# A change to a kernel

A Trainium2 kernel in Tile for eight cores. Each change is traced through the code before it is run; then its result is given, and at the end why.

## The inputs

From the reference program:

~~~python
kernel_name = 'mk_conv_preact_d2_conv_nchw768_32eb48'
~~~

The reference program's inputs, by name, type and shape, before any split over the cores:

~~~text
x: bfloat16 [2, 768, 64, 64]
L0_conv_in_proj_w: bfloat16 [1536, 768]
L0_conv_conv_w: bfloat16 [1536, 1, 3, 3]
L0_conv_conv_b: bfloat16 [1536]
L0_conv_x_proj_w: bfloat16 [56, 1536]
L0_conv_dt_w: bfloat16 [1, 1536, 48]
L0_conv_dt_b: bfloat16 [1, 1536]
L0_conv_A_log: bfloat16 [1, 1536, 4]
L0_conv_D_param: bfloat16 [1, 1536]
L0_conv_ln_g: bfloat16 [1536]
L0_conv_ln_b: bfloat16 [1536]
L0_conv_out_proj_w: bfloat16 [768, 1536]
L1_conv_W_qkv: bfloat16 [768, 768]
L1_conv_W_out: bfloat16 [768, 768]
L1_conv_temp: bfloat16 [12, 1]
~~~

## The kernel

This version passes the check below.

~~~python
import concourse.bass as bass
import concourse.tile as tile
from concourse import mybir
from contextlib import ExitStack
BF = mybir.dt.bfloat16
F32 = mybir.dt.float32
AF = mybir.ActivationFunctionType
ALU = mybir.AluOpType
AX = mybir.AxisListType
ET = mybir.EngineType
G8 = [list(range(8))]
H = 512
HALVES = [[0], [1, 2], [3, 4], [5, 6], [7]]
TU = [len(h) * H for h in HALVES]
NU = len(TU)
BASE = [sum(TU[:k]) for k in range(NU)]
TO = [t // 8 for t in TU]
OFF = [b // 8 for b in BASE]
LA = 2
def input_shard_spec():
    q = ("core_b", "hbm")
    return {
        "L0_conv_in_proj_w": (q, None),
        "L0_conv_conv_w": (q, None, None, None),
        "L0_conv_conv_b": (q,),
        "L0_conv_x_proj_w": (None, q),
        "L0_conv_dt_w": (None, q, None),
        "L0_conv_dt_b": (None, q),
        "L0_conv_A_log": (None, q, None),
        "L0_conv_D_param": (None, q),
    }
def kernel(tc: tile.TileContext, ins: dict, outs: list) -> None:
    with tc.manual_schedule(engines={ET.PE, ET.Activation, ET.DVE, ET.Pool, ET.SP}):
        body(tc, ins, outs)
def body(tc, ins, outs):
    nc = tc.nc
    PE, V, S, P, SY = nc.tensor, nc.vector, nc.scalar, nc.gpsimd, nc.sync
    x = ins["x"].rearrange("b c h w -> b c (h w)")
    out = outs[0].rearrange("b c h w -> b c (h w)")
    def gather(dst, src, repeat, kind="repeat"):
        with tc.collective(replica_groups=G8, shared_outs=[dst], sems=1) as cc:
            (recv,) = cc.sems
            inc = cc.remote_dma_broadcast_einops(dst, src, remote_sem=recv, **{kind: repeat})
            cc.wait_inc(recv, inc, acquire=[dst])
    es = ExitStack()
    cst = es.enter_context(tc.tile_pool(name="cst", bufs=1))
    wrk = es.enter_context(tc.tile_pool(name="wrk", bufs=2))
    drm = es.enter_context(tc.tile_pool(name="drm", bufs=2, space=bass.MemoryType.DRAM))
    pp = es.enter_context(tc.psum_pool(name="pp", bufs=2))
    def psum(tag, shape=(128, H), dtype=F32):
        return pp.tile(list(shape), dtype, name=tag, tag=tag, bufs={"cv": 3, "ms": 1}.get(tag, 2))
    pid_sy = SY.snap(SY.partition_id())
    bsy = SY.snap(pid_sy // 4)
    inw = wrk.tile([128, 3, 768], BF, name="inw", tag="u")
    xt = [wrk.tile([128, 6, H], BF, name="xt0", tag="u"),
          wrk.tile([128, 6, H], BF, name="xt1", tag="yb", bufs=1)]
    xk = x.rearrange("b (k p) l -> b p k l", p=128)
    for h in range(2):
        for b in range(2):
            SY.dma_start(out=xt[b][:, 3 * h:3 * h + 3], in_=xk[b, :, 3 * h:3 * h + 3, bass.ds(pid_sy * H, H)])
    def small(shape, src, name, dtype=BF):
        t = cst.tile(shape, dtype, name=name)
        S.dma_start(out=t[:], in_=src)
        return t
    with nc.allow_non_contiguous_dma("small parameter loads"):
        cw_b = small([128, 3, 9], ins["L0_conv_conv_w"].rearrange("(j p) o a b -> p j (o a b)", p=128), "cw_b")
        cb_b = small([128, 3], ins["L0_conv_conv_b"].rearrange("(j p) -> p j", p=128), "cb_b")
        xpw = small([56, 384], ins["L0_conv_x_proj_w"][:, :], "xpw")
        dtw = small([128, 3, 48], ins["L0_conv_dt_w"].rearrange("o (j p) r -> p (o j) r", p=128), "dtw")
        dtb_b = small([128, 3], ins["L0_conv_dt_b"].rearrange("o (j p) -> p (o j)", p=128), "dtb_b")
        al_b = small([128, 3, 4], ins["L0_conv_A_log"].rearrange("o (j p) n -> p (o j) n", p=128), "al_b")
        dp_b = small([128, 3], ins["L0_conv_D_param"].rearrange("o (j p) -> p (o j)", p=128), "dp_b")
        tp_b = small([128, 12], ins["L1_conv_temp"].rearrange("h o -> (h o)").partition_broadcast(128), "tp_b")
    SY.dma_start(out=inw[:], in_=ins["L0_conv_in_proj_w"].rearrange("(j p) c -> p j c", p=128))
    xc = {}
    def load_x(c):
        xc[c] = wrk.tile([128, 6, H], BF, name="xc")
        SY.dma_start(out=xc[c][:], in_=xk[bass.ds(bsy, 1), :, :, c * H:(c + 1) * H].rearrange("b p k l -> p (b k) l"))
    load_x(0)
    load_x(1)
    pid_v = V.partition_id()
    bv = V.snap(pid_v // 4)
    pid_t = PE.partition_id()
    bt4 = PE.snap((pid_t // 4) * 4)
    ident = cst.tile([128, 128], BF, name="ident")
    identf = cst.tile([128, 128], F32, name="identf")
    for t in (ident, identf):
        P.memset(t[:], 1.0)
        P.affine_select(out=t[:], in_=t[:], compare_op=ALU.is_equal, fill=0.0, base=0,
                        pattern=[[-1, 128]], channel_multiplier=1)
    def band(shape, pattern, cm, width, val, name, dtype=F32, pool=None):
        t = pool[0].tile(shape, dtype, name=name, **pool[1]) if pool else cst.tile(shape, dtype, name=name)
        P.memset(t[:], val)
        P.affine_select(out=t[:], in_=t[:], compare_op=ALU.is_ge, fill=0.0, base=0,
                        pattern=pattern, channel_multiplier=cm)
        P.affine_select(out=t[:], in_=t[:], compare_op=ALU.is_ge, fill=0.0, base=width - 1,
                        pattern=[[-a, n] for a, n in pattern], channel_multiplier=-cm)
        return t
    eg = band([128, 6, 32], [[128, 6], [-24, 32]], 1, 24, 1.0 / 192.0, "eg")
    egt = band([32, 768], [[1, 768]], -24, 24, 1.0, "egt")
    ones_b = cst.tile([128, 1], BF, name="ones_b")
    P.memset(ones_b[:], 1.0)
    nhalf = cst.tile([128, 4], F32, name="nhalf")
    P.memset(nhalf[:], -0.5)
    def group_affine(mva, n, name):
        st = cst.tile([128, 6, n, 2], F32, name=name + "_s")
        V.tensor_reduce(st[:].rearrange("p k b s -> p (k b s)"), mva[:].rearrange("p r f -> p f r"), AX.X, ALU.add)
        g_ps = psum("ms", [32, n, 2])
        for k in range(6):
            PE.matmul(g_ps[:], eg[:, k, :], st[:, k], start=(k == 0), stop=(k == 5))
        g = cst.tile([32, n, 2], F32, name=name + "_g")
        V.tensor_copy(g[:], g_ps[:])
        v = cst.tile([32, n], F32, name=name + "_v")
        V.tensor_tensor(v[:], g[:, :, 0], g[:, :, 0], ALU.mult)
        V.tensor_tensor(v[:], g[:, :, 1], v[:], ALU.subtract)
        V.tensor_scalar(v[:], v[:], 0.0, 1e-5, ALU.max, ALU.add)
        r = cst.tile([32, n, 2], F32, name=name + "_r")
        P.tensor_tensor(r[:, :, 0], v[:], nhalf[0:32, 0:n], ALU.pow)
        V.scalar_tensor_tensor(r[:, :, 1], g[:, :, 0], -1.0, r[:, :, 0], ALU.mult, ALU.mult)
        o_ps = psum("ms", [128, 6, n, 2])
        for k in range(6):
            PE.matmul(o_ps[:, k], egt[:, k * 128:(k + 1) * 128], r[:], start=True, stop=True)
        o = cst.tile([128, 6, n, 2], F32, name=name + "_o")
        V.tensor_copy(o[:], o_ps[:])
        return o
    def square_mean(mv, n):
        tmp = wrk.tile([128, 12], F32, name="mtmp")
        V.tensor_tensor(tmp[:, 0:n], mv[:, :, 0], mv[:, :, 0], ALU.mult)
        V.tensor_tensor(mv[:, :, 1], mv[:, :, 1], tmp[:, 0:n], ALU.add)
    mv = cst.tile([128, 12, 2], F32, name="mv")
    nd = 8
    scr = wrk.tile([128, H], BF, name="scr", tag="db", bufs=3)
    for i in range(nd, 12):
        k, b = divmod(i, 2)
        S.activation(scr[:], xt[b][:, k], AF.Copy, scale=1.0 / H, accum_out=mv[:, i, 0:1])
        S.activation(scr[:], xt[b][:, k], AF.Square, scale=float(H) ** -0.5, accum_out=mv[:, i, 1:2])
    bs = cst.tile([128, 8, 6], F32, name="bs")
    for i in range(nd):
        k, b = divmod(i, 2)
        V.bn_stats(bs[:, i], xt[b][:, k])
        V.bn_aggr(mv[:, i], bs[:, i])
    square_mean(mv[:, 0:nd], nd)
    mva = cst.tile([128, 8, 24], F32, name="mva")
    gather(mva[:], mv[:].rearrange("p k s -> p (k s)"), "R p f -> S p R f")
    inT = wrk.tile([128, 6, 384], BF, name="inT", tag="de")
    for k in range(6):
        tp = psum("ya", [128, 384], BF)
        for j in range(3):
            PE.transpose(tp[:, j * 128:(j + 1) * 128], inw[:, j, k * 128:(k + 1) * 128], ident[:])
        S.copy(inT[:, k], tp[:])
    def to_f32(t, shape, name):
        o = cst.tile(shape, F32, name=name)
        V.tensor_copy(o[:], t[:])
        return o
    cw = to_f32(cw_b, [128, 3, 9], "cw")
    cb = to_f32(cb_b, [128, 3], "cb")
    dtb = to_f32(dtb_b, [128, 3], "dtb")
    dp = to_f32(dp_b, [128, 3], "dp")
    dg = cst.tile([128, 3, 9, 128], BF, name="dg")
    dD = cst.tile([128, 3, 128], BF, name="dD")
    for j in range(3):
        for t in range(9):
            V.tensor_scalar(dg[:, j, t], ident[:], cw[:, j, t:t + 1], None, ALU.mult)
    xpT = cst.tile([128, 3, 56], BF, name="xpT")
    dtT = cst.tile([48, 384], BF, name="dtT")
    tp = psum("ya", [128, 3, 56], BF)
    for j in range(3):
        PE.transpose(tp[:, j], xpw[:, j * 128:(j + 1) * 128], ident[0:56, 0:56])
    S.copy(xpT[:], tp[:])
    tp = psum("ya", [48, 384], BF)
    for j in range(3):
        PE.transpose(tp[:, j * 128:(j + 1) * 128], dtw[:, j], ident[:])
    S.copy(dtT[:], tp[:])
    ga1 = group_affine(mva, 2, "g1")
    own = cst.tile([128, 6, 1, 2], F32, name="own")
    V.tensor_copy(own[:], ga1[:, :, bass.ds(bv, 1), :])
    inS = cst.tile([128, 6, 384], BF, name="inS")
    for k in range(6):
        V.tensor_scalar(inS[:, k], inT[:, k], own[:, k, 0, 0:1], None, ALU.mult)
    tb = cst.tile([128, 6], BF, name="tb")
    V.tensor_copy(tb[:], own[:, :, 0, 1])
    ib = cst.tile([128, 3], F32, name="ib")
    def in_bias():
        ps = psum("ms", [128, 3])
        for j in range(3):
            for k in range(6):
                PE.matmul(ps[:, j:j + 1], inT[:, k, j * 128:(j + 1) * 128], tb[:, k:k + 1], start=(k == 0), stop=(k == 5))
        V.tensor_copy(ib[:], ps[:])
    A = cst.tile([128, 3, 4], F32, name="A")
    xp, u, xd, dgx, de, Bc, xs = {}, {}, {}, {}, {}, {}, {}
    unit_of = {i: (k, n) for k in range(NU) for n, i in enumerate(HALVES[k])}
    def in_proj(i, j):
        if j == 0:
            xp[i] = wrk.tile([128, 3, 10, 66], BF, name="xp")
            P.memset(xp[i][:, :, :, 0:66:65], 0.0)
            if i == 0:
                P.memset(xp[i][:, :, 0, :], 0.0)
            if i == 7:
                P.memset(xp[i][:, :, 9, :], 0.0)
        ps = psum("mm")
        for k in range(6):
            PE.matmul(ps[:], inS[:, k, j * 128:(j + 1) * 128], xc[i][:, k], start=(k == 0), stop=(k == 5))
        if i == 0 and j == 0:
            in_bias()
        S.activation(xp[i][:, j, 1:9, 1:65], ps[:].rearrange("p (a b) -> p a b", b=64),
                     AF.Identity, bias=ib[:, j:j + 1])
        if j == 2:
            if i > 0:
                P.tensor_copy(xp[i - 1][:, :, 9, 1:65], xp[i][:, :, 1, 1:65])
                P.tensor_copy(xp[i][:, :, 0, 1:65], xp[i - 1][:, :, 8, 1:65])
            if i + 2 < 8:
                load_x(i + 2)
    cvp = {}
    def conv(i, j):
        k, s = unit_of[i]
        if j == 0 and s == 0:
            u[k] = wrk.tile([128, 3, TU[k]], BF, name="u")
        ps = cvp[j] = psum("cv")
        for t in range(9):
            dy, dx = divmod(t, 3)
            PE.matmul(ps[:].rearrange("p (a b) -> p a b", b=64), dg[:, j, t],
                      xp[i][:, j, dy:dy + 8, dx:dx + 64], start=(t == 0), stop=(t == 8))
        if j == 2:
            for jj in range(3):
                S.activation(u[k][:, jj, s * H:(s + 1) * H], cvp[jj][:], AF.Silu, bias=cb[:, jj:jj + 1])
    def xproj(i):
        k, s = unit_of[i]
        ps = psum("ms", [56, H])
        for j in range(3):
            PE.matmul(ps[:], xpT[:, j], u[k][:, j, s * H:(s + 1) * H], start=(j == 0), stop=(j == 2))
        xd[i] = wrk.tile([56, H], BF, name="xd")
        S.copy(xd[i][:], ps[:])
        dgx[i] = wrk.tile([56, 8, H], BF, name="dgx", bufs=1)
        gather(dgx[i][:], xd[i][:], "R p f -> S p R f")
    def xsum(i):
        k, s = unit_of[i]
        if s == 0:
            Bc[k] = [wrk.tile([128, TU[k]], BF, name="Bc%d" % n) for n in range(8)]
        xs[i] = wrk.tile([56, H], BF, name="xs")
        ps = psum("ms", [56, H])
        for r in range(4):
            PE.matmul(ps[:], ident[0:56, 0:56], dgx[i][:, bass.ds(bt4 + r, 1), :].rearrange("p o f -> p (o f)"),
                      start=(r == 0), stop=(r == 3))
        S.copy(xs[i][:], ps[:])
        bcd = drm.tile([8, H], BF, name="bcd")
        SY.dma_start(out=bcd[:], in_=xs[i][48:56, :])
        for n in (0, 4, 1, 5, 2, 6, 3, 7):
            SY.dma_start(out=Bc[k][n][:, s * H:(s + 1) * H], in_=bcd[n, :].partition_broadcast(128))
    def dtproj(i):
        k, s = unit_of[i]
        if s == 0:
            de[k] = wrk.tile([128, 3, TU[k]], BF, name="de")
        ps = [psum("cv") for _ in range(3)]
        for j in range(3):
            PE.matmul(ps[j][:], dtT[:, j * 128:(j + 1) * 128], xs[i][0:48, :], start=True, stop=True)
        for j in range(3):
            S.activation(de[k][:, j, s * H:(s + 1) * H], ps[j][:], AF.Softplus, bias=dtb[:, j:j + 1])
    hs = cst.tile([128, 12], F32, name="hs")
    V.memset(hs[:], 0.0)
    steps = [(k, j, n) for k in range(NU) for j in range(3) for n in range(4)]
    NS = len(steps)
    dA, db, hh, gg, dus, ya, yb, yr = {}, {}, {}, {}, {}, {}, {}, {}
    def ahead(s):
        k, j, n = steps[s]
        t = TU[k]
        if n == 0:
            dus[j] = wrk.tile([128, t], BF, name="du")
            V.tensor_tensor(dus[j][:], de[k][:, j], u[k][:, j], ALU.mult)
        dA[s] = wrk.tile([128, t], F32, name="dA", bufs=3)
        S.activation(dA[s][:], de[k][:, j], AF.Exp, scale=A[:, j, n:n + 1])
        db[s] = wrk.tile([128, t], BF, name="db", bufs=3)
        P.tensor_tensor(db[s][:], dus[j][:], Bc[k][n][:], ALU.mult)
    def scan(s):
        k, j, n = steps[s]
        hh[s] = wrk.tile([128, TU[k]], BF, name="hh", bufs=3)
        V.tensor_tensor_scan(hh[s][:], dA[s][:], db[s][:], hs[:, 4 * j + n:4 * j + n + 1], ALU.mult, ALU.add)
    def cmul(s):
        k, j, n = steps[s]
        t = TU[k]
        gg[s] = wrk.tile([128, t], BF, name="g", bufs=3)
        V.tensor_tensor(gg[s][:], hh[s][:], Bc[k][4 + n][:], ALU.mult)
        P.tensor_copy(hs[:, 4 * j + n:4 * j + n + 1], hh[s][:, t - 1:t])
    def yacc(s):
        k, j, n = steps[s]
        hv = range(TU[k] // H)
        if n == 0:
            if j == 0:
                yb[k] = wrk.tile([128, 8, 3, TO[k]], BF, name="yb", bufs=1)
            ya[j] = [psum("ya") for _ in hv]
            for h in hv:
                PE.matmul(ya[j][h][:], dD[:, j], u[k][:, j, h * H:(h + 1) * H], start=True, stop=False)
        for h in hv:
            PE.matmul(ya[j][h][:], ident[:], gg[s][:, h * H:(h + 1) * H], start=False, stop=(n == 3))
        if n == 3:
            r = H // TO[k]
            for h in hv:
                S.copy(yb[k][:, r * h:r * h + r, j, :], ya[j][h][:].rearrange("p (s t) -> p s t", t=TO[k]))
            if j == 2:
                yr[k] = wrk.tile([128, 8, 3, TO[k]], BF, name="yr", bufs=1)
                gather(yr[k][:], yb[k][:], "R p S c f -> S p R c f", "rearrange")
    xr = cst.tile([128, 6, 2, 512], BF, name="xr")
    owT = cst.tile([128, 12, 768], BF, name="owT")
    wb = cst.tile([128, 6], F32, name="wb")
    stg = {}
    def ow_load():
        gb = wrk.tile([128, 2, 1536], BF, name="gbc", tag="yr", bufs=1)
        stg["g"], stg["b"] = gb[:, 0], gb[:, 1]
        SY.dma_start(out=stg["g"], in_=ins["L0_conv_ln_g"][:].partition_broadcast(128))
        SY.dma_start(out=stg["b"], in_=ins["L0_conv_ln_b"][:].partition_broadcast(128))
    def ow_nat(m):
        stg[m] = wrk.tile([128, 1536], BF, name="nat", tag="dA", bufs=3)
        SY.dma_start(out=stg[m][:], in_=ins["L0_conv_out_proj_w"][m * 128:(m + 1) * 128, :])
    def ow_prep(m):
        nat = stg[m]
        pr = wrk.tile([128, 1536], BF, name="owp", tag="sq", bufs=1)
        P.tensor_tensor(pr[:], nat[:], stg["b"], ALU.mult)
        S.activation(pr[:], pr[:], AF.Copy, accum_out=wb[:, m:m + 1])
        sm = wrk.tile([128, 1], F32, name="owm")
        V.scalar_tensor_tensor(nat[:], nat[:], 1.0, stg["g"], ALU.mult, ALU.mult, accum_out=sm[:])
        V.tensor_scalar(sm[:], sm[:], -1.0 / 1536.0, None, ALU.mult)
        V.tensor_scalar(nat[:], nat[:], sm[:], None, ALU.add)
        for a, b in ((0, 8), (8, 12)):
            tp = psum("ya", [128, b - a, 128], BF)
            for k in range(a, b):
                PE.transpose(tp[:, k - a], nat[:, k * 128:(k + 1) * 128], ident[:])
            S.copy(owT[:, a:b, m * 128:(m + 1) * 128], tp[:])
    def xr_load(k):
        for b in range(2):
            SY.dma_start(out=xr[:, :, b, OFF[k]:OFF[k] + TO[k]], in_=xk[b, :, :, bass.ds(pid_sy * TO[k] + BASE[k], TO[k])])
    bs2 = cst.tile([128, 6, 2, NU, 6], F32, name="bs2")
    op = {}
    def op_sq(k, part):
        if part == 0:
            op["sq"] = wrk.tile([128, 8, 3, TO[k]], BF, name="sq", bufs=1)
        a, b = 2 * part, 2 * part + 2
        P.tensor_tensor(op["sq"][:, a:b], yr[k][:, a:b], yr[k][:, a:b], ALU.mult)
    def yview(t, b, d, n):
        return t.rearrange("p (b q) j t -> p b q j t", b=2)[:, b, d // 3, d % 3, :]
    def op_stats(k):
        n = TO[k]
        ps = psum("ms", [128, 2, 2])
        for b in range(2):
            for s, src in ((0, yr[k]), (1, op["sq"])):
                for d in range(12):
                    PE.matmul(ps[0:n, b, s:s + 1], yview(src[:], b, d, n), ones_b[:], start=(d == 0), stop=(d == 11))
        sm = wrk.tile([128, 2, 2], F32, name="sm")
        V.tensor_scalar(sm[0:n], ps[0:n], 1.0 / 1536.0, None, ALU.mult)
        vv = wrk.tile([128, 2], F32, name="vv")
        V.tensor_tensor(vv[0:n], sm[0:n, :, 0], sm[0:n, :, 0], ALU.mult)
        V.tensor_tensor(vv[0:n], sm[0:n, :, 1], vv[0:n], ALU.subtract)
        V.tensor_scalar(vv[0:n], vv[0:n], 0.0, 1e-5, ALU.max, ALU.add)
        op["rs"] = wrk.tile([128, 2], F32, name="rs")
        P.tensor_tensor(op["rs"][0:n], vv[0:n], nhalf[0:n, 0:2], ALU.pow)
    def op_bcast(k):
        n = TO[k]
        ps = psum("ms", [128, 2, n])
        for b in range(2):
            rt = wrk.tile([128, 128], F32, name="rt")
            V.tensor_scalar(rt[0:n], identf[0:n], 0.0, op["rs"][0:n, b:b + 1], ALU.mult, ALU.add)
            PE.matmul(ps[:, b], rt[0:n], identf[0:n, 0:n], start=True, stop=True)
        op["rb"] = wrk.tile([128, 1, 2, n], F32, name="rb", bufs=1)
        V.tensor_copy(op["rb"][:, 0], ps[:])
    def op_mm(k, m2):
        n = TO[k]
        y = yr[k][:].rearrange("p (b q) j t -> p b q j t", b=2)
        ps = psum("mm", [128, 2, 2, n])
        for mi in range(2):
            m = 2 * m2 + mi
            for d in range(12):
                PE.matmul(ps[:, mi], owT[:, d, m * 128:(m + 1) * 128], y[:, :, d // 3, d % 3, :],
                          start=(d == 0), stop=(d == 11))
        z = wrk.tile([128, 2, 2, n], BF, name="z")
        V.tensor_tensor(z[:], ps[:], op["rb"][:].broadcast_to([128, 2, 2, n]), ALU.mult)
        for mi in range(2):
            m = 2 * m2 + mi
            xs_ = xr[:, m, :, OFF[k]:OFF[k] + n]
            V.scalar_tensor_tensor(xs_, z[:, mi], wb[:, m:m + 1], xs_, ALU.add, ALU.add)
            for b in range(2):
                V.bn_stats(bs2[:, m, b, k], xr[:, m, b, OFF[k]:OFF[k] + n])
    late = {}
    def late_weights(name, m):
        if m == 0:
            tags = {"L1_conv_W_qkv": ("xc", "xc"), "L1_conv_W_out": ("u", "de")}[name]
            late[name] = [wrk.tile([128, 3, 768], BF, name=name + str(h), tag=tags[h]) for h in range(2)]
        nat = wrk.tile([128, 768], BF, name="nat2", tag="xp")
        SY.dma_start(out=nat[:], in_=ins[name][m * 128:(m + 1) * 128, :])
        tp = psum("mm", [128, 6, 128], BF)
        for k in range(6):
            PE.transpose(tp[:, k], nat[:, k * 128:(k + 1) * 128], ident[:])
        for h in range(2):
            S.copy(late[name][h][:, :, m * 128:(m + 1) * 128], tp[:, 3 * h:3 * h + 3])
    def lw(name, k, m):
        return late[name][k // 3][:, k % 3, m * 128:(m + 1) * 128]
    W1, W2 = "L1_conv_W_qkv", "L1_conv_W_out"
    S.activation(A[:], al_b[:], AF.Exp)
    V.tensor_scalar(A[:], A[:], -1.0, None, ALU.mult)
    for j in range(3):
        in_proj(0, j)
    ow_load()
    for m in range(3):
        ow_nat(m)
    for j in range(3):
        in_proj(1, j)
    for j in range(3):
        conv(0, j)
    for j in range(3):
        V.tensor_scalar(dD[:, j], ident[:], dp[:, j:j + 1], None, ALU.mult)
    xproj(0)
    for m in range(3):
        ow_prep(m)
        ow_nat(m + 3)
    xsum(0)
    dtproj(0)
    for m in range(3, 6):
        ow_prep(m)
    def IP(i, *js):
        return [lambda j=j: in_proj(i, j) for j in js]
    def CV(i, *js):
        return [lambda j=j: conv(i, j) for j in js]
    def F(fn, *a):
        return [lambda: fn(*a)]
    plan = {}
    def at(k, j, n, fns):
        plan.setdefault((k, 4 * j + n), []).extend(fns)
    for k in range(NU - 1):
        nxt = HALVES[k + 1]
        a = nxt[0]
        if a < 7:
            at(k, 0, 0, IP(a + 1, 0, 1))
            at(k, 0, 1, IP(a + 1, 2) + CV(a, 0))
            at(k, 0, 2, CV(a, 1, 2))
            at(k, 0, 3, F(xproj, a))
        else:
            at(k, 0, 0, CV(a, 0))
            at(k, 0, 1, CV(a, 1))
            at(k, 0, 2, CV(a, 2) + F(xproj, a))
        if len(nxt) == 2:
            b = nxt[1]
            if b < 7:
                at(k, 0, 3, IP(b + 1, 0))
                at(k, 1, 0, IP(b + 1, 1, 2))
            at(k, 1, 0, CV(b, 0))
            at(k, 1, 1, CV(b, 1, 2))
            at(k, 1, 2, F(xproj, b))
            at(k, 1, 2, F(xsum, a))
            at(k, 2, 0, F(xsum, b))
            at(k, 2, 1, F(dtproj, a) + F(dtproj, b))
        else:
            at(k, 1, 1, F(xsum, a))
            at(k, 1, 2, F(dtproj, a))
    for k in range(1, NU):
        o = k - 1
        for p_ in range(4):
            at(k, 1, p_ - 1 if p_ else 0, F(op_sq, o, p_))
        at(k, 1, 3, F(op_stats, o))
        at(k, 2, 0, F(op_bcast, o))
        at(k, 2, 1, F(op_mm, o, 0))
        at(k, 2, 2, F(op_mm, o, 1))
        at(k, 2, 3, F(op_mm, o, 2))
    for k in range(NU):
        at(min(k + 1, 3), 0, 0 if k < 4 else 1, F(xr_load, k))
    for m in range(6):
        at(4, 0, m // 2, F(late_weights, W1, m))
        at(4, 1, m // 2, F(late_weights, W2, m))
    for s in range(LA):
        ahead(s)
    for s in range(NS + 2):
        if s < NS:
            k, j, n = steps[s]
            if s + LA < NS and steps[s + LA][0] == k:
                ahead(s + LA)
            scan(s)
        if 0 <= s - 1 < NS:
            cmul(s - 1)
        if s < NS:
            for fn in plan.get((k, 4 * j + n), ()):
                fn()
            if s + LA < NS and steps[s + LA][0] != k:
                ahead(s + LA)
        if 0 <= s - 2:
            yacc(s - 2)
    o = NU - 1
    for p_ in range(4):
        op_sq(o, p_)
    op_stats(o)
    op_bcast(o)
    for m2 in range(3):
        op_mm(o, m2)
    hsel = band([12, 768], [[1, 768]], -64, 64, 1.0, "hsel", pool=(wrk, dict(tag="u")))
    hselb = cst.tile([12, 768], BF, name="hselb")
    P.tensor_copy(hselb[:], hsel[:])
    hmask = band([128, 6, 12], [[128, 6], [-64, 12]], 1, 64, 1.0, "hmask")
    mv2 = cst.tile([128, 12, 2], F32, name="mv2")
    for k in range(6):
        for b in range(2):
            V.bn_aggr(mv2[:, 2 * k + b], bs2[:, k, b].rearrange("p c s -> p (c s)"))
    square_mean(mv2[:], 12)
    mva2 = cst.tile([128, 8, 24], F32, name="mva2")
    gather(mva2[:], mv2[:].rearrange("p k s -> p (k s)"), "R p f -> S p R f")
    ga2 = group_affine(mva2, 2, "g2")
    def trio(b, name, tags):
        t = [wrk.tile([128, 2, H], BF, name="%s%d%d" % (name, b, i), tag=tags[i],
                      **({"bufs": 3} if tags[i] in ("g", "hh", "db") else {})) for i in range(3)]
        return [t[k // 2][:, k % 2] for k in range(6)]
    def single(b, name, tag):
        t = wrk.tile([128, 6, H], BF, name="%s%d" % (name, b), tag=tag, bufs=1)
        return [t[:, k] for k in range(6)]
    B = [dict(), dict()]
    for b in range(2):
        B[b]["x1"] = [xr[:, k, b] for k in range(6)]
    B[0].update(xn=single(0, "xn", "yr"), w=single(0, "w", "yb"), w2=single(0, "w2", "sq"), wp=trio(0, "wp", ("Bc0", "Bc1", "Bc2")))
    B[1].update(xn=single(1, "xn", "dgx"), w=trio(1, "w", ("Bc3", "Bc4", "Bc5")), w2=trio(1, "w2", ("Bc6", "Bc7", "hh")),
                wp=trio(1, "wp", ("g", "g", "g")))
    def sb_norm(b):
        for k in range(6):
            V.tensor_scalar(B[b]["xn"][k], B[b]["x1"][k], ga2[:, k, b, 0:1], ga2[:, k, b, 1:2], ALU.mult, ALU.add)
        B[b]["nsq"] = cst.tile([128, 6], F32, name="nsq%d" % b)
    def sb_qkv(b, m):
        ps = psum("mm")
        for k in range(6):
            PE.matmul(ps[:], lw(W1, k, m), B[b]["xn"][k], start=(k == 0), stop=(k == 5))
        S.activation(B[b]["w2"][m], ps[:], AF.Square, accum_out=B[b]["nsq"][:, m:m + 1])
        V.tensor_copy(B[b]["w"][m], ps[:])
    def sb_norms_exchange(b):
        B[b]["nsa"] = cst.tile([128, 8, 6], F32, name="nsa%d" % b)
        gather(B[b]["nsa"][:], B[b]["nsq"][:], "R p f -> S p R f")
    def sb_pi(b):
        inv = wrk.tile([128, 6], F32, name="inv")
        V.tensor_reduce(inv[:], B[b]["nsa"][:].rearrange("p r f -> p f r"), AX.X, ALU.add)
        V.tensor_scalar(inv[:], inv[:], 1e-24, None, ALU.max)
        V.reciprocal(inv[:], inv[:])
        sel = wrk.tile([128, 6, 12], BF, name="sel")
        for k in range(6):
            V.scalar_tensor_tensor(sel[:, k], hmask[:, k], inv[:, k:k + 1], tp_b[:], ALU.mult, ALU.mult)
        lgt = psum("ms", [128, 4, 12])
        for t in range(4):
            for k in range(6):
                PE.matmul(lgt[:, t], B[b]["w2"][k][:, t * 128:(t + 1) * 128], sel[:, k], start=(k == 0), stop=(k == 5))
        mx = wrk.tile([128, 4], F32, name="mx")
        V.tensor_reduce(mx[:], lgt[:], AX.X, ALU.max)
        e = wrk.tile([128, 4, 12], F32, name="e")
        V.tensor_tensor(e[:], lgt[:], mx[:].unsqueeze(2).broadcast_to([128, 4, 12]), ALU.subtract)
        S.activation(e[:], e[:], AF.Exp)
        sx = wrk.tile([128, 4], F32, name="sx")
        V.tensor_reduce(sx[:], e[:], AX.X, ALU.add)
        V.reciprocal(sx[:], sx[:])
        pit = wrk.tile([128, 4, 12], BF, name="pit")
        V.tensor_tensor(pit[:], e[:], sx[:].unsqueeze(2).broadcast_to([128, 4, 12]), ALU.mult)
        tp = psum("ms", [12, 4, 128], BF)
        for t in range(4):
            PE.transpose(tp[:, t], pit[:, t], ident[:])
        pi = wrk.tile([12, H], BF, name="pi")
        pis = wrk.tile([12, 1], F32, name="pis")
        S.activation(pi[:], tp[:].rearrange("h a b -> h (a b)"), AF.Copy, accum_out=pis[:])
        B[b]["pi"], B[b]["pis"] = pi, pis
    def sb_dots(b):
        dots = cst.tile([128, 12], F32, name="dots%d" % b)
        ps = psum("ms", [128, 6])
        for k in range(6):
            PE.matmul(ps[:, k:k + 1], hsel[:, k * 128:(k + 1) * 128], B[b]["pis"][:], start=True, stop=True)
        V.tensor_copy(dots[:, 6:12], ps[:])
        for k in range(6):
            ps = psum("ya")
            PE.matmul(ps[:], hselb[:, k * 128:(k + 1) * 128], B[b]["pi"][:], start=True, stop=True)
            V.tensor_tensor(B[b]["wp"][k], ps[:], B[b]["w"][k], ALU.mult)
            sc = wrk.tile([128, H], BF, name="sc", tag="du")
            V.scalar_tensor_tensor(sc[:], B[b]["wp"][k], 1.0, B[b]["w"][k], ALU.mult, ALU.mult, accum_out=dots[:, k:k + 1])
        B[b]["dta"] = cst.tile([128, 8, 12], F32, name="dta%d" % b)
        gather(B[b]["dta"][:], dots[:], "R p f -> S p R f")
    def sb_attn(b):
        ds = wrk.tile([128, 12], F32, name="ds")
        V.tensor_reduce(ds[:], B[b]["dta"][:].rearrange("p r f -> p f r"), AX.X, ALU.add)
        V.tensor_scalar(ds[:, 6:12], ds[:, 6:12], 1e-8, None, ALU.add)
        V.reciprocal(ds[:, 6:12], ds[:, 6:12])
        V.tensor_tensor(ds[:, 0:6], ds[:, 0:6], ds[:, 6:12], ALU.mult)
        V.tensor_scalar(ds[:, 0:6], ds[:, 0:6], 1.0, -1.0, ALU.add, ALU.mult)
        V.reciprocal(ds[:, 0:6], ds[:, 0:6])
        for k in range(6):
            V.tensor_scalar(B[b]["wp"][k], B[b]["wp"][k], ds[:, k:k + 1], None, ALU.mult)
    def sb_out(b, m):
        ps = psum("mm")
        for k in range(6):
            PE.matmul(ps[:], lw(W2, k, m), B[b]["wp"][k], start=(k == 0), stop=(k == 5))
        ob = wrk.tile([128, H], BF, name="ob", tag="db", bufs=3)
        V.tensor_tensor(ob[:], ps[:], B[b]["x1"][m], ALU.add)
        ogs = [wrk.tile([128, 1536], BF, name="og0", tag="dA", bufs=3),
               wrk.tile([128, 1024], BF, name="og1", tag="xp"),
               wrk.tile([128, 1536], BF, name="og2", tag="dA", bufs=3)]
        where = [(0, 0), (0, 512), (1, 0), (2, 0), (2, 1024)]
        with tc.collective(replica_groups=G8, shared_outs=[o[:] for o in ogs], sems=1) as cc:
            (recv,) = cc.sems
            inc = 0
            for k in range(NU):
                g, o = where[k]
                dst = ogs[g][:, o:o + TU[k]].rearrange("p (r t) -> p r t", r=8)
                inc += cc.remote_dma_broadcast_einops(dst, ob[:, OFF[k]:OFF[k] + TO[k]], remote_sem=recv, repeat="R p t -> S p R t")
            cc.wait_inc(recv, inc, acquire=[o[:] for o in ogs])
        for og, lo, n in ((ogs[0], 0, 1536), (ogs[1], 1536, 1024), (ogs[2], 2560, 1536)):
            SY.dma_start(out=out[b, m * 128:(m + 1) * 128, lo:lo + n], in_=og[:])
    sb_norm(0)
    for m in range(6):
        sb_qkv(0, m)
    sb_norms_exchange(0)
    sb_norm(1)
    for m in range(3):
        sb_qkv(1, m)
    sb_pi(0)
    sb_dots(0)
    for m in range(3, 6):
        sb_qkv(1, m)
    sb_norms_exchange(1)
    sb_attn(0)
    for m in range(3):
        sb_out(0, m)
    sb_pi(1)
    for m in range(3, 5):
        sb_out(0, m)
    sb_dots(1)
    sb_out(0, 5)
    sb_attn(1)
    for m in range(6):
        sb_out(1, m)
    es.close()
~~~

## The check

Each version is built for the chip and then run in the instruction-level simulator with its race detector on. The run must end, and the outputs must be finite and agree with the reference within bounds. A version can fail by a data race, a semaphore race, a deadlock, NaN or inf, wrong values, a read of memory that it has not written, or a refusal by the build. The simulator fills memory that was never written with NaN and refuses most reads of bytes that still belong to an earlier tile. Tile gives a tile its slot at its first write; tiles of one tag take their slots in the order in which the code first writes them, while other ready work may be reordered; a deadlock over slots is found when the kernel is built.

## Change 1, to the kernel above

~~~diff
--- before.py
+++ after.py
@@ -76,8 +76,21 @@
     def load_x(c):
         xc[c] = wrk.tile([128, 6, H], BF, name="xc")
         SY.dma_start(out=xc[c][:], in_=xk[bass.ds(bsy, 1), :, :, c * H:(c + 1) * H].rearrange("b p k l -> p (b k) l"))
+    stg = {}
+    def ow_nat(m):
+        stg[m] = wrk.tile([128, 1536], BF, name="nat", tag=("dA", "dA", "dA", "de", "nat", "nat")[m],
+                          bufs=(3, 3, 3, 2, 1, 1)[m])
+        SY.dma_start(out=stg[m][:], in_=ins["L0_conv_out_proj_w"][m * 128:(m + 1) * 128, :])
+    gb = wrk.tile([128, 2, 1536], BF, name="gbc", tag="yr", bufs=1)
+    stg["g"], stg["b"] = gb[:, 0], gb[:, 1]
+    SY.dma_start(out=stg["g"], in_=ins["L0_conv_ln_g"][:].partition_broadcast(128))
+    SY.dma_start(out=stg["b"], in_=ins["L0_conv_ln_b"][:].partition_broadcast(128))
     load_x(0)
+    for m in range(2):
+        ow_nat(m)
     load_x(1)
+    for m in range(2, 5):
+        ow_nat(m)
     pid_v = V.partition_id()
     bv = V.snap(pid_v // 4)
     pid_t = PE.partition_id()
@@ -171,6 +184,25 @@
     for j in range(3):
         PE.transpose(tp[:, j * 128:(j + 1) * 128], dtw[:, j], ident[:])
     S.copy(dtT[:], tp[:])
+    owT = cst.tile([128, 12, 768], BF, name="owT")
+    wb = cst.tile([128, 6], F32, name="wb")
+    def ow_prep(m):
+        nat = stg[m]
+        pr = wrk.tile([128, 1536], BF, name="owp", tag="sq", bufs=1)
+        P.tensor_tensor(pr[:], nat[:], stg["b"], ALU.mult)
+        sm = wrk.tile([128, 1], F32, name="owm")
+        V.scalar_tensor_tensor(nat[:], nat[:], 1.0, stg["g"], ALU.mult, ALU.mult, accum_out=sm[:])
+        V.tensor_scalar(sm[:], sm[:], -1.0 / 1536.0, None, ALU.mult)
+        V.tensor_scalar(nat[:], nat[:], sm[:], None, ALU.add)
+        stg["p"] = pr
+    def ow_sum(m):
+        S.activation(stg["p"][:], stg["p"][:], AF.Copy, accum_out=wb[:, m:m + 1])
+    def ow_tr(m):
+        for a, b in ((0, 8), (8, 12)):
+            tp = psum("cv", [128, b - a, 128], BF)
+            for k in range(a, b):
+                PE.transpose(tp[:, k - a], stg[m][:, k * 128:(k + 1) * 128], ident[:])
+            S.copy(owT[:, a:b, m * 128:(m + 1) * 128], tp[:])
     ga1 = group_affine(mva, 2, "g1")
     own = cst.tile([128, 6, 1, 2], F32, name="own")
     V.tensor_copy(own[:], ga1[:, :, bass.ds(bv, 1), :])
@@ -189,63 +221,82 @@
     A = cst.tile([128, 3, 4], F32, name="A")
     xp, u, xd, dgx, de, Bc, xs = {}, {}, {}, {}, {}, {}, {}
     unit_of = {i: (k, n) for k in range(NU) for n, i in enumerate(HALVES[k])}
+    def xp_new(i):
+        xp[i] = wrk.tile([128, 3, 10, 66], BF, name="xp")
+        P.memset(xp[i][:, :, :, 0:66:65], 0.0)
+        if i == 0:
+            P.memset(xp[i][:, :, 0, :], 0.0)
+        if i == 7:
+            P.memset(xp[i][:, :, 9, :], 0.0)
     def in_proj(i, j):
         if j == 0:
-            xp[i] = wrk.tile([128, 3, 10, 66], BF, name="xp")
-            P.memset(xp[i][:, :, :, 0:66:65], 0.0)
-            if i == 0:
-                P.memset(xp[i][:, :, 0, :], 0.0)
-            if i == 7:
-                P.memset(xp[i][:, :, 9, :], 0.0)
+            xp_new(i)
         ps = psum("mm")
         for k in range(6):
             PE.matmul(ps[:], inS[:, k, j * 128:(j + 1) * 128], xc[i][:, k], start=(k == 0), stop=(k == 5))
-        if i == 0 and j == 0:
-            in_bias()
-        S.activation(xp[i][:, j, 1:9, 1:65], ps[:].rearrange("p (a b) -> p a b", b=64),
-                     AF.Identity, bias=ib[:, j:j + 1])
-        if j == 2:
-            if i > 0:
-                P.tensor_copy(xp[i - 1][:, :, 9, 1:65], xp[i][:, :, 1, 1:65])
+        if j == 2 and i + 2 < 8:
+            load_x(i + 2)
+        def evac():
+            S.activation(xp[i][:, j, 1:9, 1:65], ps[:].rearrange("p (a b) -> p a b", b=64),
+                         AF.Identity, bias=ib[:, j:j + 1])
+            if j == 2 and i > 0:
+                if i > 1:
+                    P.tensor_copy(xp[i - 1][:, :, 9, 1:65], xp[i][:, :, 1, 1:65])
                 P.tensor_copy(xp[i][:, :, 0, 1:65], xp[i - 1][:, :, 8, 1:65])
-            if i + 2 < 8:
-                load_x(i + 2)
-    cvp = {}
+        return evac
+    def in_proj_row():
+        ps = psum("ms", [128, 3, 64])
+        for j in range(3):
+            for k in range(6):
+                PE.matmul(ps[:, j], inS[:, k, j * 128:(j + 1) * 128], xc[1][:, k, 0:64], start=(k == 0), stop=(k == 5))
+        for j in range(3):
+            S.activation(xp[0][:, j, 9, 1:65], ps[:, j], AF.Identity, bias=ib[:, j:j + 1])
     def conv(i, j):
         k, s = unit_of[i]
         if j == 0 and s == 0:
             u[k] = wrk.tile([128, 3, TU[k]], BF, name="u")
-        ps = cvp[j] = psum("cv")
+        ps = psum("cv")
         for t in range(9):
             dy, dx = divmod(t, 3)
             PE.matmul(ps[:].rearrange("p (a b) -> p a b", b=64), dg[:, j, t],
                       xp[i][:, j, dy:dy + 8, dx:dx + 64], start=(t == 0), stop=(t == 8))
-        if j == 2:
-            for jj in range(3):
-                S.activation(u[k][:, jj, s * H:(s + 1) * H], cvp[jj][:], AF.Silu, bias=cb[:, jj:jj + 1])
+        def evac():
+            S.activation(u[k][:, j, s * H:(s + 1) * H], ps[:], AF.Silu, bias=cb[:, j:j + 1])
+        return evac
     def xproj(i):
         k, s = unit_of[i]
         ps = psum("ms", [56, H])
         for j in range(3):
             PE.matmul(ps[:], xpT[:, j], u[k][:, j, s * H:(s + 1) * H], start=(j == 0), stop=(j == 2))
-        xd[i] = wrk.tile([56, H], BF, name="xd")
-        S.copy(xd[i][:], ps[:])
-        dgx[i] = wrk.tile([56, 8, H], BF, name="dgx", bufs=1)
-        gather(dgx[i][:], xd[i][:], "R p f -> S p R f")
+        def evac():
+            xd[i] = wrk.tile([56, H], BF, name="xd")
+            S.copy(xd[i][:], ps[:])
+            dgx[i] = wrk.tile([56, 8, H], BF, name="dgx", bufs=1)
+            gather(dgx[i][:], xd[i][:], "R p f -> S p R f")
+        return evac
     def xsum(i):
         k, s = unit_of[i]
         if s == 0:
             Bc[k] = [wrk.tile([128, TU[k]], BF, name="Bc%d" % n) for n in range(8)]
-        xs[i] = wrk.tile([56, H], BF, name="xs")
         ps = psum("ms", [56, H])
         for r in range(4):
             PE.matmul(ps[:], ident[0:56, 0:56], dgx[i][:, bass.ds(bt4 + r, 1), :].rearrange("p o f -> p (o f)"),
                       start=(r == 0), stop=(r == 3))
-        S.copy(xs[i][:], ps[:])
-        bcd = drm.tile([8, H], BF, name="bcd")
-        SY.dma_start(out=bcd[:], in_=xs[i][48:56, :])
+        def evac():
+            xs[i] = wrk.tile([56, H], BF, name="xs")
+            S.copy(xs[i][:], ps[:])
+            if i == 0:
+                return
+            bcd = drm.tile([8, H], BF, name="bcd")
+            SY.dma_start(out=bcd[:], in_=xs[i][48:56, :])
+            for n in (0, 4, 1, 5, 2, 6, 3, 7):
+                SY.dma_start(out=Bc[k][n][:, s * H:(s + 1) * H], in_=bcd[n, :].partition_broadcast(128))
+        return evac
+    def rows0():
         for n in (0, 4, 1, 5, 2, 6, 3, 7):
-            SY.dma_start(out=Bc[k][n][:, s * H:(s + 1) * H], in_=bcd[n, :].partition_broadcast(128))
+            ps = psum("mm")
+            PE.matmul(ps[:], ident[0:56, 48 + n:49 + n].broadcast_to([56, 128]), xs[0][:], start=True, stop=True)
+            V.tensor_copy(Bc[0][n][:], ps[:])
     def dtproj(i):
         k, s = unit_of[i]
         if s == 0:
@@ -253,8 +304,10 @@
         ps = [psum("cv") for _ in range(3)]
         for j in range(3):
             PE.matmul(ps[j][:], dtT[:, j * 128:(j + 1) * 128], xs[i][0:48, :], start=True, stop=True)
-        for j in range(3):
-            S.activation(de[k][:, j, s * H:(s + 1) * H], ps[j][:], AF.Softplus, bias=dtb[:, j:j + 1])
+        def evac():
+            for j in range(3):
+                S.activation(de[k][:, j, s * H:(s + 1) * H], ps[j][:], AF.Softplus, bias=dtb[:, j:j + 1])
+        return evac
     hs = cst.tile([128, 12], F32, name="hs")
     V.memset(hs[:], 0.0)
     steps = [(k, j, n) for k in range(NU) for j in range(3) for n in range(4)]
@@ -299,31 +352,6 @@
                 yr[k] = wrk.tile([128, 8, 3, TO[k]], BF, name="yr", bufs=1)
                 gather(yr[k][:], yb[k][:], "R p S c f -> S p R c f", "rearrange")
     xr = cst.tile([128, 6, 2, 512], BF, name="xr")
-    owT = cst.tile([128, 12, 768], BF, name="owT")
-    wb = cst.tile([128, 6], F32, name="wb")
-    stg = {}
-    def ow_load():
-        gb = wrk.tile([128, 2, 1536], BF, name="gbc", tag="yr", bufs=1)
-        stg["g"], stg["b"] = gb[:, 0], gb[:, 1]
-        SY.dma_start(out=stg["g"], in_=ins["L0_conv_ln_g"][:].partition_broadcast(128))
-        SY.dma_start(out=stg["b"], in_=ins["L0_conv_ln_b"][:].partition_broadcast(128))
-    def ow_nat(m):
-        stg[m] = wrk.tile([128, 1536], BF, name="nat", tag="dA", bufs=3)
-        SY.dma_start(out=stg[m][:], in_=ins["L0_conv_out_proj_w"][m * 128:(m + 1) * 128, :])
-    def ow_prep(m):
-        nat = stg[m]
-        pr = wrk.tile([128, 1536], BF, name="owp", tag="sq", bufs=1)
-        P.tensor_tensor(pr[:], nat[:], stg["b"], ALU.mult)
-        S.activation(pr[:], pr[:], AF.Copy, accum_out=wb[:, m:m + 1])
-        sm = wrk.tile([128, 1], F32, name="owm")
-        V.scalar_tensor_tensor(nat[:], nat[:], 1.0, stg["g"], ALU.mult, ALU.mult, accum_out=sm[:])
-        V.tensor_scalar(sm[:], sm[:], -1.0 / 1536.0, None, ALU.mult)
-        V.tensor_scalar(nat[:], nat[:], sm[:], None, ALU.add)
-        for a, b in ((0, 8), (8, 12)):
-            tp = psum("ya", [128, b - a, 128], BF)
-            for k in range(a, b):
-                PE.transpose(tp[:, k - a], nat[:, k * 128:(k + 1) * 128], ident[:])
-            S.copy(owT[:, a:b, m * 128:(m + 1) * 128], tp[:])
     def xr_load(k):
         for b in range(2):
             SY.dma_start(out=xr[:, :, b, OFF[k]:OFF[k] + TO[k]], in_=xk[b, :, :, bass.ds(pid_sy * TO[k] + BASE[k], TO[k])])
@@ -343,14 +371,16 @@
             for s, src in ((0, yr[k]), (1, op["sq"])):
                 for d in range(12):
                     PE.matmul(ps[0:n, b, s:s + 1], yview(src[:], b, d, n), ones_b[:], start=(d == 0), stop=(d == 11))
-        sm = wrk.tile([128, 2, 2], F32, name="sm")
-        V.tensor_scalar(sm[0:n], ps[0:n], 1.0 / 1536.0, None, ALU.mult)
-        vv = wrk.tile([128, 2], F32, name="vv")
-        V.tensor_tensor(vv[0:n], sm[0:n, :, 0], sm[0:n, :, 0], ALU.mult)
-        V.tensor_tensor(vv[0:n], sm[0:n, :, 1], vv[0:n], ALU.subtract)
-        V.tensor_scalar(vv[0:n], vv[0:n], 0.0, 1e-5, ALU.max, ALU.add)
-        op["rs"] = wrk.tile([128, 2], F32, name="rs")
-        P.tensor_tensor(op["rs"][0:n], vv[0:n], nhalf[0:n, 0:2], ALU.pow)
+        def rest():
+            sm = wrk.tile([128, 2, 2], F32, name="sm")
+            V.tensor_scalar(sm[0:n], ps[0:n], 1.0 / 1536.0, None, ALU.mult)
+            vv = wrk.tile([128, 2], F32, name="vv")
+            V.tensor_tensor(vv[0:n], sm[0:n, :, 0], sm[0:n, :, 0], ALU.mult)
+            V.tensor_tensor(vv[0:n], sm[0:n, :, 1], vv[0:n], ALU.subtract)
+            V.tensor_scalar(vv[0:n], vv[0:n], 0.0, 1e-5, ALU.max, ALU.add)
+            op["rs"] = wrk.tile([128, 2], F32, name="rs")
+            P.tensor_tensor(op["rs"][0:n], vv[0:n], nhalf[0:n, 0:2], ALU.pow)
+        return rest
     def op_bcast(k):
         n = TO[k]
         ps = psum("ms", [128, 2, n])
@@ -358,61 +388,71 @@
             rt = wrk.tile([128, 128], F32, name="rt")
             V.tensor_scalar(rt[0:n], identf[0:n], 0.0, op["rs"][0:n, b:b + 1], ALU.mult, ALU.add)
             PE.matmul(ps[:, b], rt[0:n], identf[0:n, 0:n], start=True, stop=True)
-        op["rb"] = wrk.tile([128, 1, 2, n], F32, name="rb", bufs=1)
-        V.tensor_copy(op["rb"][:, 0], ps[:])
+        def rest():
+            op["rb"] = wrk.tile([128, 1, 2, n], F32, name="rb", bufs=1)
+            V.tensor_copy(op["rb"][:, 0], ps[:])
+        return rest
     def op_mm(k, m2):
         n = TO[k]
         y = yr[k][:].rearrange("p (b q) j t -> p b q j t", b=2)
-        ps = psum("mm", [128, 2, 2, n])
+        ps = psum("cv", [128, 2, 2, n])
         for mi in range(2):
             m = 2 * m2 + mi
             for d in range(12):
                 PE.matmul(ps[:, mi], owT[:, d, m * 128:(m + 1) * 128], y[:, :, d // 3, d % 3, :],
                           start=(d == 0), stop=(d == 11))
-        z = wrk.tile([128, 2, 2, n], BF, name="z")
-        V.tensor_tensor(z[:], ps[:], op["rb"][:].broadcast_to([128, 2, 2, n]), ALU.mult)
-        for mi in range(2):
-            m = 2 * m2 + mi
-            xs_ = xr[:, m, :, OFF[k]:OFF[k] + n]
-            V.scalar_tensor_tensor(xs_, z[:, mi], wb[:, m:m + 1], xs_, ALU.add, ALU.add)
-            for b in range(2):
-                V.bn_stats(bs2[:, m, b, k], xr[:, m, b, OFF[k]:OFF[k] + n])
+        def rest():
+            z = wrk.tile([128, 2, 2, n], BF, name="z")
+            V.tensor_tensor(z[:], ps[:], op["rb"][:].broadcast_to([128, 2, 2, n]), ALU.mult)
+            for mi in range(2):
+                m = 2 * m2 + mi
+                xs_ = xr[:, m, :, OFF[k]:OFF[k] + n]
+                V.scalar_tensor_tensor(xs_, z[:, mi], wb[:, m:m + 1], xs_, ALU.add, ALU.add)
+                for b in range(2):
+                    V.bn_stats(bs2[:, m, b, k], xr[:, m, b, OFF[k]:OFF[k] + n])
+        return rest
     late = {}
     def late_weights(name, m):
         if m == 0:
             tags = {"L1_conv_W_qkv": ("xc", "xc"), "L1_conv_W_out": ("u", "de")}[name]
             late[name] = [wrk.tile([128, 3, 768], BF, name=name + str(h), tag=tags[h]) for h in range(2)]
-        nat = wrk.tile([128, 768], BF, name="nat2", tag="xp")
+        nat = wrk.tile([128, 768], BF, name="nat2", tag="nat", bufs=1)
         SY.dma_start(out=nat[:], in_=ins[name][m * 128:(m + 1) * 128, :])
         tp = psum("mm", [128, 6, 128], BF)
         for k in range(6):
             PE.transpose(tp[:, k], nat[:, k * 128:(k + 1) * 128], ident[:])
-        for h in range(2):
-            S.copy(late[name][h][:, :, m * 128:(m + 1) * 128], tp[:, 3 * h:3 * h + 3])
+        def evac():
+            for h in range(2):
+                S.copy(late[name][h][:, :, m * 128:(m + 1) * 128], tp[:, 3 * h:3 * h + 3])
+        return evac
     def lw(name, k, m):
         return late[name][k // 3][:, k % 3, m * 128:(m + 1) * 128]
     W1, W2 = "L1_conv_W_qkv", "L1_conv_W_out"
     S.activation(A[:], al_b[:], AF.Exp)
+    xp_fill = [in_proj(0, 0)]
+    in_bias()
     V.tensor_scalar(A[:], A[:], -1.0, None, ALU.mult)
-    for j in range(3):
-        in_proj(0, j)
-    ow_load()
-    for m in range(3):
-        ow_nat(m)
-    for j in range(3):
-        in_proj(1, j)
-    for j in range(3):
-        conv(0, j)
+    xp_fill.append(in_proj(0, 1))
+    for f in xp_fill:
+        f()
+    in_proj(0, 2)()
+    in_proj_row()
+    cv = [conv(0, j) for j in range(3)]
+    for f in cv:
+        f()
     for j in range(3):
         V.tensor_scalar(dD[:, j], ident[:], dp[:, j:j + 1], None, ALU.mult)
-    xproj(0)
-    for m in range(3):
+    xproj(0)()
+    for m in range(5):
         ow_prep(m)
-        ow_nat(m + 3)
-    xsum(0)
-    dtproj(0)
-    for m in range(3, 6):
-        ow_prep(m)
+        ow_sum(m)
+        if m < 3:
+            in_proj(1, m)()
+            ow_tr(m)
+    xsum(0)()
+    f = dtproj(0)
+    f()
+    rows0()
     def IP(i, *js):
         return [lambda j=j: in_proj(i, j) for j in js]
     def CV(i, *js):
@@ -427,65 +467,86 @@
         a = nxt[0]
         if a < 7:
             at(k, 0, 0, IP(a + 1, 0, 1))
-            at(k, 0, 1, IP(a + 1, 2) + CV(a, 0))
-            at(k, 0, 2, CV(a, 1, 2))
+            at(k, 0, 1, IP(a + 1, 2))
+            at(k, 0, 2, CV(a, 0, 1, 2))
             at(k, 0, 3, F(xproj, a))
+            at(k, 1, 1, F(xsum, a))
+            at(k, 1, 3, F(dtproj, a))
         else:
-            at(k, 0, 0, CV(a, 0))
-            at(k, 0, 1, CV(a, 1))
-            at(k, 0, 2, CV(a, 2) + F(xproj, a))
+            at(k, 0, 1, CV(a, 0, 1))
+            at(k, 0, 2, CV(a, 2))
+            at(k, 0, 3, F(xproj, a))
+            at(k, 1, 1, F(xsum, a))
+            at(k, 1, 2, F(dtproj, a))
         if len(nxt) == 2:
             b = nxt[1]
             if b < 7:
-                at(k, 0, 3, IP(b + 1, 0))
-                at(k, 1, 0, IP(b + 1, 1, 2))
-            at(k, 1, 0, CV(b, 0))
-            at(k, 1, 1, CV(b, 1, 2))
+                at(k, 0, 3, IP(b + 1, 0, 1))
+                at(k, 1, 0, IP(b + 1, 2))
+            at(k, 1, 1, CV(b, 0, 1, 2))
             at(k, 1, 2, F(xproj, b))
-            at(k, 1, 2, F(xsum, a))
             at(k, 2, 0, F(xsum, b))
-            at(k, 2, 1, F(dtproj, a) + F(dtproj, b))
-        else:
-            at(k, 1, 1, F(xsum, a))
-            at(k, 1, 2, F(dtproj, a))
+            at(k, 2, 1, F(dtproj, b))
+    at(0, 1, 0, F(ow_tr, 3))
+    at(0, 1, 2, F(ow_tr, 4) + F(ow_nat, 5))
+    at(0, 2, 2, F(ow_prep, 5) + F(ow_sum, 5))
+    at(0, 2, 3, F(ow_tr, 5))
     for k in range(1, NU):
         o = k - 1
         for p_ in range(4):
-            at(k, 1, p_ - 1 if p_ else 0, F(op_sq, o, p_))
+            at(k, 1, 1 + p_ // 2, F(op_sq, o, p_))
         at(k, 1, 3, F(op_stats, o))
-        at(k, 2, 0, F(op_bcast, o))
-        at(k, 2, 1, F(op_mm, o, 0))
-        at(k, 2, 2, F(op_mm, o, 1))
-        at(k, 2, 3, F(op_mm, o, 2))
+        at(k, 2, 2, F(op_bcast, o))
+        at(k, 2, 3, F(op_mm, o, 0))
+        at(k + 1, 0, 0, F(op_mm, o, 1))
+        at(k + 1, 0, 1 if k + 1 < NU else 0, F(op_mm, o, 2))
     for k in range(NU):
         at(min(k + 1, 3), 0, 0 if k < 4 else 1, F(xr_load, k))
     for m in range(6):
-        at(4, 0, m // 2, F(late_weights, W1, m))
+        at(4, 0, 2 + m // 3, F(late_weights, W1, m))
         at(4, 1, m // 2, F(late_weights, W2, m))
     for s in range(LA):
         ahead(s)
+    deferred = []
+    def run(fns):
+        for fn in fns:
+            d = fn()
+            if d:
+                deferred.append(d)
+    def flush():
+        for d in deferred:
+            d()
+        deferred.clear()
     for s in range(NS + 2):
         if s < NS:
             k, j, n = steps[s]
-            if s + LA < NS and steps[s + LA][0] == k:
+            fresh = s + LA < NS and steps[s + LA][0] != steps[s + LA - 1][0]
+            if fresh:
+                flush()
+            if s + LA < NS:
                 ahead(s + LA)
+            flush()
             scan(s)
         if 0 <= s - 1 < NS:
             cmul(s - 1)
         if s < NS:
-            for fn in plan.get((k, 4 * j + n), ()):
-                fn()
-            if s + LA < NS and steps[s + LA][0] != k:
-                ahead(s + LA)
+            run(plan.get((k, 4 * j + n), ()))
+        elif s == NS:
+            flush()
+            run(plan.get((NU, 0), ()))
         if 0 <= s - 2:
             yacc(s - 2)
+    flush()
     o = NU - 1
     for p_ in range(4):
         op_sq(o, p_)
-    op_stats(o)
-    op_bcast(o)
-    for m2 in range(3):
-        op_mm(o, m2)
+    op_stats(o)()
+    op_bcast(o)()
+    r = [op_mm(o, 0), op_mm(o, 1)]
+    r[0]()
+    r.append(op_mm(o, 2))
+    r[1]()
+    r[2]()
     hsel = band([12, 768], [[1, 768]], -64, 64, 1.0, "hsel", pool=(wrk, dict(tag="u")))
     hselb = cst.tile([12, 768], BF, name="hselb")
     P.tensor_copy(hselb[:], hsel[:])
~~~

### Trace

1. Hunks, in order.
 - Setup loads: `gbc` (tag `yr`) and `nat` 0-4 (tags `dA`×3, `de`, new `nat` with one buffer) are issued early on SP.
 - `owT` and `wb` move up; `ow_prep` splits into `ow_prep`, `ow_sum`, `ow_tr`, and its transposes go from `ya` to `cv`.
 - `xp_new` is factored out; `in_proj`, `conv`, `xproj`, `xsum`, `dtproj` return closures that evacuate PSUM.
 - `in_proj_row` (tag `ms`) and `rows0` (tag `mm`) are new; `bcd` is skipped for i = 0.
 - `op_stats`, `op_bcast`, `op_mm` (now `cv`) and `late_weights` (`nat2` now tag `nat`) return closures.
 - The prologue, the plan, the main loop (`run`, `flush`, `fresh`) and the tail are reordered.

2. SBUF space: does the new `nat` tag (3072 B) fit?
 - `cst`: parameters, identities, eg, egt, ones_b and nhalf 5952; two group_affine sets 576; mv, bs, mva 1056; float copies 224; dg 6912; dD 768; xpT 352; dtT 768; own 64; inS 4608; tb, ib, A, hs 192; xr 12288; owT 18432; wb and bs2 1472; hselb 1536; hmask 288; mv2 and mva2 864; late small tiles 1344. Sum 57696.
 - `wrk`: u 12288, yb 6144, xc 12288, db 6144, mtmp 128, de 12288, xp 7936, xd 2048, dgx 8192, Bc 32768, xs 2048, du 4096, dA 12288, hh and g 12288, yr and sq 12288, owm, sm, vv, rs 256, rt, rb, z 4096, nat 3072, late small tiles 3328. Sum 153984.
 - Total 211680. The Trainium skill's SBUF page gives 224 KiB less a 16 KiB scratch, about 208 KiB. It fits with about 1,200 B left. PSUM: cv 3, ms 1, ya 2, mm 2, eight banks.

3. Tag `de`, two buffers: nat3, inT, de[0], de[1]. Can de[0] starve while nat3 lives until `at(0, 1, 0, F(ow_tr, 3))`? inT's last reader is `in_bias()`, early in the prologue, so one slot is free when `dtproj(0)` evacuates. Slots come from a free pool, so de[0] takes inT's. de[1] is first written by the evacuation of `dtproj(1)`, traced at (0,1,3) and flushed at (0,2,0), after `ow_tr(3)`. Closed.

4. Tags `dA`, `nat`, `yr`, `sq`. nat0-2 end with `ow_tr(0..2)` in the prologue, before `ahead(0)`. nat5 follows `ow_tr(4)` in the same entry, `F(ow_tr, 4) + F(ow_nat, 5)`; nat2 follows `ow_tr(5)`. `gbc` is last read by `ow_prep(5)` at (0,2,2); yr[0] is first written at (1,0,1). Each `owp` is read by its `ow_sum` before the next `ow_prep`.

5. Halo of chunk 0. `in_proj(1,2)` no longer fills row 9 of xp[0] (`if i > 1:`). Who does? `in_proj_row` writes `xp[0][:, j, 9, 1:65]` from `xc[1][:, k, 0:64]`, the first 64-pixel row of chunk 1, with the same weights and bias; columns 0 and 65 come from the memset. It is traced before `conv(0, j)`. `load_x(2)` takes xc[0]'s slot, and xc[1] stays until `load_x(3)` after `in_proj(1,2)`. `ib` is copied out by `in_bias()` before the first evacuation.

6. `rows0`: the stationary operand is column 48+n of `ident` broadcast to [56,128], the moving one xs[0] [56,512]. Output row m is the sum over p of ident[p,48+n]·xs[p,f], or xs[48+n,f] on all 128 partitions. That is the value the DRAM broadcast gave; bf16 times 1.0 in fp32 returns exactly. Partition step and start are ordinary. VectorE reads PSUM and writes Bc[0], created in `xsum(0)`.

7. Deferred closures against readers, middle unit k = 1 (a = 3, b = 4).
 - (0,1) `in_proj(4,2)`; flush at (0,2) fills xp[3] row 9; then `conv(3,*)` at (0,2).
 - Its Silu is flushed at (0,3) before `xproj(3)`; the gather is issued at (1,0); `xsum(3)` at (1,1); xs flushed at (1,2); `dtproj(3)` at (1,3).
 - `conv(4)` (1,1), `xproj(4)` (1,2), `xsum(4)` (2,0), `dtproj(4)` (2,1). dgx[4] is gathered at the flush of (1,3), after `xsum(3)` read dgx[3].
 - de[2] must be whole before `ahead` of unit 2 at (2,2): there `fresh` is true and `flush()` precedes `ahead`. Closed.

8. Banks held across a step. `ms`: xproj (0,3), xsum (1,1), xproj (1,2), op_stats (1,3), xsum (2,0), op_bcast (2,2), one per step. `cv`: three in (0,2), (1,1), (1,3), (2,1); at k = 3, (0,1) holds conv 7 ×2 plus one `op_mm`, three. `mm`: at most two for in_proj.

9. `late_weights` at `at(4, 0, 2 + m // 3, ...)` puts three `mm` tiles in one step with two buffers and deferred copies. Does PE's third transpose hang?
 - At (4,0,2) transposes m = 0, 1 fill both slots; m = 2 waits for m = 0's copies, traced at the next flush.
 - ScalarE, before those copies, has only the Exp of `ahead` at (4,0,3). It needs the dA slot freed by `scan(s-1)`, fed by Pool's db; none needs PE work behind m = 2.
 - `yacc` in that iteration is for (4,0,0), n = 0, so no `S.copy` intervenes. At (4,0,3) it is (4,0,1), again none.
 - The copies run, the slot frees, m = 2 proceeds, and m = 5 likewise. A stall, not a cycle. W2 has two per step.

10. yr (one buffer) and the late `op_mm`. `op_mm(o,2)` is traced at (k+1,0,1) in `run`, before `yacc(s-2)` in that iteration gathers the next yr, so its reads come first. For unit 3, `plan[(5, 0)]` runs at s == NS, and yr[4] is gathered at NS+1. `op["rb"]` is read in `rest` before the next `op_bcast` rewrites it: unit 3's last ones go in the `flush()` after the loop. `op["rs"]` is set by the flush of (2,0), before (2,2).

11. Weighing. The riskiest new accesses are the third `mm` tile of `late_weights`, closed by ScalarE's stream holding no PE-dependent instruction ahead of the copies, and de[0], closed by inT's free slot. SBUF is narrow but adds up. No ordering, value or unwritten read was found broken, so the forecast is that this version passes, with the slot allocation the main doubt.

Verdict before the run: it passes the check (chance of passing: 77 in 100).

### Result

The version passed the check.

## Why change 1 passed

A near version deadlocked:

~~~text
concourse.bass_interp.DeadlockException: Deadlock detected!
Tile yr_1585 (needed by I-1586, InstRemoteDMABroadcastHostgenTriggerAnt from kernel.py::41) is waiting for a slot of tag 'yr' (without tag= or offset=, a tile's tag is its name) of pool 'wrk' (bufs=1); all of that tag's slots are held by yr_1084.
If the tiles on a line above must be live at the same time, raise bufs= for their tag or give some of them another tag.
Core 0, ins I-1587, InstRegisterAlu from kernel.py::41 deadlocked waiting for instruction I-1586, InstRemoteDMABroadcastHostgenTriggerAnt from kernel.py::41 to start in instruction I-1587
[cut]
~~~

From that version to this one (the hunks that bear on the fault; 3 others are left out):

~~~diff
--- before.py
+++ after.py
@@ -496,10 +495,10 @@
         o = k - 1
         for p_ in range(4):
-            at(k, 1, p_, F(op_sq, o, p_))
-        at(k, 2, 0, F(op_stats, o))
+            at(k, 1, 1 + p_ // 2, F(op_sq, o, p_))
+        at(k, 1, 3, F(op_stats, o))
         at(k, 2, 2, F(op_bcast, o))
         at(k, 2, 3, F(op_mm, o, 0))
-        at(k + 1, 0, 1, F(op_mm, o, 1))
-        at(k + 1, 0, 2, F(op_mm, o, 2))
+        at(k + 1, 0, 0, F(op_mm, o, 1))
+        at(k + 1, 0, 1 if k + 1 < NU else 0, F(op_mm, o, 2))
     for k in range(NU):
         at(min(k + 1, 3), 0, 0 if k < 4 else 1, F(xr_load, k))
@@ -530,10 +532,9 @@
         if s < NS:
             run(plan.get((k, 4 * j + n), ()))
+        elif s == NS:
+            flush()
+            run(plan.get((NU, 0), ()))
         if 0 <= s - 2:
             yacc(s - 2)
-    flush()
-    run(plan.get((NU, 1), ()))
-    flush()
-    run(plan.get((NU, 2), ()))
     flush()
     o = NU - 1
~~~

The tag that broke in the near version is `yr`, which has one buffer. Its slot cannot close a cycle if its holder has no reader left in program order when the next `yr[k]` is gathered in the `yacc` of a unit's last step. This version traces unit 3's last reads inside the loop: `elif s == NS:` runs `flush()` and `run(plan.get((NU, 0), ()))` before `yacc(s - 2)`. With `at(k + 1, 0, 0, F(op_mm, o, 1))` and `at(k + 1, 0, 1 if k + 1 < NU else 0, F(op_mm, o, 2))`, the last two of the three `op_mm` calls that read `yr[3]` come at s = NS. The gather of `yr[4]` comes from `yacc` of the last step, at s = NS + 1.

The near version put these at (k+1, 0, 1) and (k+1, 0, 2). For k + 1 = 5 they ran as `run(plan.get((NU, 1), ()))` and `run(plan.get((NU, 2), ()))` after the loop, so after that gather. For earlier units only `op_mm(o, 2)` is late: `yacc` for (k,2,3) runs at (k+1,0,1), after that step's plan entry, so `op_mm(o, 1)` at (k+1,0,1) precedes the gather and `op_mm(o, 2)` at (k+1,0,2) follows it. This version moves `op_mm(o, 2)` to (k+1,0,1), before the gather. The message names `yr_1585` waiting on `yr_1084`; which unit that is, is not printed. Slots are given in code order of first write (the check's text).

The trace in hindsight. Step 10 decided it: both late `op_mm` calls precede the next `yr` gather, in the loop and at s == NS. Step 8 counts the banks held across a step, and its "at most two for in_proj" holds for `mm`: `rows0` takes eight `mm` tiles in the prologue, each copied out at once, and step 9 treats `late_weights` separately. Step 8's "one per step" for `ms` is right for unit 1. Step 2 rests on byte sums for a total about 1,200 B under the limit; the build accepted the space, though the sum itself is not confirmed by it. The result settles the doubts over space, de[0] and the third `mm` tile of `late_weights` for the simulator; nothing was run on a chip.

To carry over. When work is deferred past a loop boundary, list the last reader of each single-buffer tag and check that the code traces it before the next tile of that tag is first written, in the last trip as well as a middle one.
